# A change to a kernel

A Trainium2 kernel in raw Bass. Each change is traced through the code before it is run; then its result is given, and at the end why.

## The inputs

From the reference program:

~~~python
kernel_name = 'mk_gnn_resnorm_d4_gnn_r32_1eed57'
~~~

The reference program's inputs, by name, type and shape:

~~~text
x: float32 [50000, 128]
src: int32 [100000]
dst: int32 [100000]
L0_gnn_W1: float32 [128, 256]
L0_gnn_b1: float32 [256]
L0_gnn_W2: float32 [256, 128]
L0_gnn_b2: float32 [128]
L1_gnn_ws0: float32 [128, 256]
L1_gnn_wn0: float32 [128, 256]
L1_gnn_b0: float32 [256]
L1_gnn_ws1: float32 [256, 256]
L1_gnn_wn1: float32 [256, 256]
L1_gnn_b1: float32 [256]
L1_gnn_ws2: float32 [256, 128]
L1_gnn_wn2: float32 [256, 128]
L1_gnn_b2: float32 [128]
L2_gnn_W_msg: float32 [128, 128]
L2_gnn_b_msg: float32 [128]
L2_gnn_W_att: float32 [256, 1]
L2_gnn_b_att: float32 [1]
L2_gnn_W_ih: float32 [384, 128]
L2_gnn_b_ih: float32 [384]
L2_gnn_W_hh: float32 [384, 128]
L2_gnn_b_hh: float32 [384]
L2_gnn_gamma: float32 [128]
L2_gnn_beta: float32 [128]
L3_gnn_W_neigh: float32 [128, 128]
L3_gnn_b_neigh: float32 [128]
L3_gnn_W_self: float32 [128, 128]
L3_gnn_b_self: float32 [128]
~~~

## The kernel

This version passes the check below. Parts that the changes do not touch are left out, as marked.

~~~python
import math
from contextlib import ExitStack
import concourse.bass as bass
from concourse import mybir
F32 = mybir.dt.float32
F32R = mybir.dt.float32r
BF16 = mybir.dt.bfloat16
I32 = mybir.dt.int32
U32 = mybir.dt.uint32
ALU = mybir.AluOpType
ACT = mybir.ActivationFunctionType
AX_X = mybir.AxisListType.X
P = 128
# ... lines 14 to 17 left out
BLK = 4
GRP = BLK * P
T = -(-NODES // GRP)
NPAD = T * GRP
LAST = NODES - (T - 1) * GRP
LASTP = LAST // BLK
SG = 4
SGN = SG * GRP
NSG = -(-T // SG)
KL = 5
K = 1 + SG * (KL - 1)
SLOTS = NSG * K
CELLS_ALL = NSG * SG * KL
# ... lines 31 to 33 left out
EC = -(-EDGES // P)
TAIL = EDGES - (P - 1) * EC
FULL = EDGES // (P * P)
LEFT = EDGES - FULL * P * P
LEAD = 4
CW = 800
PER = GRP // P * 2
COLS = CW // PER
OFFS = 6
# ... lines 43 to 50 stand in the diff
PADV = 2000000
MW = D + 4
KEEP = 4
# ... lines 54 to 83 left out
PIECES = ((0, 6), (6, 14), (14, 24), (24, 36), (36, 50), (50, 64), (64, 82), (82, T))
# ... lines 85 to 119 left out
def group_of(table, t, b=BLK):
    v = table.rearrange("(t p b) f -> t p (b f)", p=P, b=b)
    return v[bass.ds(t, 1)].rearrange("o p f -> (o p) f")
def slab_of(table, t):
    return table[bass.ds(t, 1)].rearrange("o p f -> (o p) f")
def build_program(nc, x, src, dst, w1, b1, w2, b2, ws0, wn0, sb0, ws1, wn1, sb1, ws2, wn2, sb2,
# ... lines 126 to 133 left out
    t_x0 = dram("t_x0", (2 * NPAD, D))
# ... lines 135 to 157 left out
    inv_n = sb("inv_n", [P, T * BLK])
    selfinv_n = sb("selfinv_n", [P, T * BLK])
    iota = sb("iota", [P, GRP])
    ident = sb("ident", [P, P])
# ... lines 162 to 196 left out
    bank = [top.enter_context(nc.psum_tensor(f"bank{i}", [P, 512], F32)) for i in range(8)]
# ... lines 198 to 208 left out
        def sem(self, name):
            self.own_sems.append(nc.alloc_semaphore(f"{self.name}_{name}"))
            return self.own_sems[-1]
# ... lines 212 to 238 left out
    def sort_and_scale():
        with ExitStack() as ctx:
            ph = Phase(ctx, "so")
            tmp, sem = ph.tile, ph.sem
            BL = FULL + 1
            si, di, ni = (tmp(n, [P, BL, P], I32) for n in ("src_i", "dst_i", "next_i"))
            sf, df, nf = (tmp(n, [P, BL, P]) for n in ("src_f", "dst_f", "next_f"))
            ends = tmp("ends", [P, BL, P])
            coded, scrap = (t[:, :, :].bitcast(F32) for t in (si, di))
            seen, total = tmp("seen", [P, 5]), tmp("total", [P, 5])
            ones, zeros = tmp("ones", [P, P]), tmp("zeros", [P, 512], BF16)
            below, corner = tmp("below", [P, P]), tmp("corner", [P, P])
# ... lines 251 to 280 stand in the diff
            parted, started, ready = sem("parted"), sem("started"), sem("ready")
            picked, moved, judged, judgement = sem("picked"), sem("moved"), sem("judged"), sem("judgement")
            cummed, shifted, counted, rooted, inverted = (sem("cummed"), sem("shifted"), sem("counted"),
                                                          sem("rooted"), sem("inverted"))
            flipped, copied, kept_d = sem("flipped"), sem("copied"), sem("kept_d")
            loaded, scaled, stored = ph.sems("loaded", AHEAD), sem("scaled"), ph.sems("stored", AHEAD)
# ... lines 287 to 290 left out
            def by_block(tile):
                return tile[:, :].rearrange("p (j i) -> p j i", i=PER)
            def spread(small):
                return small[:, 0:COLS].rearrange("p (j o) -> p j o", o=1).broadcast_to([P, COLS, PER])
            def by_group(tile):
                return tile[:, :].rearrange("p (t b) -> p t b", b=BLK)
            @block.gpsimd
            def _(pool):
                pool.iota(idxi[:, :], pattern=[[1, GRP]], base=0, channel_multiplier=0).then_inc(made, 1)
                pool.iota(e_i[:, :], pattern=[[P, CW]], base=-LEAD * P, channel_multiplier=1).then_inc(made, 1)
                pool.iota(bound_i[:, :].rearrange("p (j i) -> p j i", i=PER), pattern=[[GRP, COLS], [0, PER]],
# ... lines 302 to 308 stand in the diff
                pool.memset(corner[:, :], 0.0).then_inc(made, 1)
                for k in range(KL):
                    pool.memset(low[:, k:k + 1], float(LOW[k])).then_inc(made, 1)
# ... lines 312 to 331 stand in the diff
                rest = LEFT // P
                for tile, e, off in ((si, src, 0), (di, dst, 0), (ni, dst, 1)):
                    sp.dma_start(tile[:, 0:FULL, :], e[off:off + many].rearrange("(b q p) -> q b p", q=P, p=P))\
                      .then_inc(got, 16)
                    sp.dma_start(tile[0:rest, FULL, :],
                                 e[off + many:off + many + rest * P].rearrange("(q p) -> q p", p=P))\
# ... lines 338 to 351 stand in the diff
                        load_rows(t - 2 + AHEAD)
                sp.wait_ge(copied, 2)
# ... lines 354 to 359 left out
            def _(pe):
                pe.wait_ge(made, MADE)
# ... lines 362 to 374 stand in the diff
                    pe.matmul(bank[2 + n][:, :], zeros[:, 0:P], zeros[:, :], start=True, stop=False,
                              skip_group_check=True)
                pe.wait_ge(parted, 1)
                pe.matmul(bank[0][:, 0:COLS], ones[:, :], part[:, :], start=True, stop=True).then_inc(started, 1)
# ... lines 379 to 414 left out
                pe.matmul(bank[0][:, 0:5], ones[:, :], seen[:, :], start=True, stop=True).then_inc(judgement, 1)
                pe.wait_ge(inverted, len(PIECES))
                for i, tile in enumerate((dinv_n, inv_n)):
                    for k in range(BLK):
                        last = pe.transpose(bank[2 + i][0:T, k * P:(k + 1) * P], by_group(tile)[:, :, k], ident[:, :])
# ... lines 420 to 426 stand in the diff
                    act.wait_ge(counted, i + 1)
                    a, b = PIECES[i]
                    act.activation(root[:, a:b, :], root[:, a:b, :], ACT.Sqrt).then_inc(rooted, 1)
                take_root(0)
                for t in range(T):
# ... lines 432 to 434 left out
                    act.wait_ge(loaded[t % AHEAD], t // AHEAD * 16 + 16)
# ... lines 436 to 444 left out
            def _(dve):
                steps = [0]
                def then(ins):
                    steps[0] += 1
                    ins.then_inc(chain, 1)
                    dve.wait_ge(chain, steps[0])
                flat = [t[:, :, :].rearrange("p b i -> p (b i)") for t in (si, di, ni, sf, df, nf, ends)]
                si_, di_, ni_, sf_, df_, nf_, ends_ = flat
                coded_, scrap_ = (t.rearrange("p b i -> p (b i)") for t in (coded, scrap))
# ... lines 454 to 457 left out
                dve.memset(bm_r[:, :, :], 0.0).then_inc(padded, 1)
                dve.memset(d_t[:, 0:LEAD], float(PADV))
# ... lines 460 to 526 stand in the diff
                then(dve.tensor_tensor(more[:, :], start[:, 2:COLS + 2], start[:, 1:COLS + 1], ALU.subtract))
                dve.tensor_tensor(by_block(a), by_block(above), spread(here), ALU.mult)
                then(dve.tensor_scalar(more[:, :], more[:, :], -float(GRP), 0.0, ALU.add, ALU.max))
                v = base[:, 1:COLS + 1].rearrange("p (g r) -> p g r", r=SG)
                w = more[:, :].rearrange("p (g r) -> p g r", r=SG)
                dve.tensor_tensor(by_block(c), by_block(rank), spread(start), ALU.subtract)
                then(dve.tensor_copy(v[:, :, 1], w[:, :, 0]))
                dve.tensor_tensor(c[:, :], c[:, :], a[:, :], ALU.subtract)
                then(dve.tensor_tensor(v[:, :, 2], v[:, :, 1], w[:, :, 1], ALU.add))
                then(dve.tensor_tensor(v[:, :, 3], v[:, :, 2], w[:, :, 2], ALU.add))
                dve.tensor_scalar(over[:, :], c[:, :], float(GRP), None, ALU.is_ge)
# ... lines 538 to 569 stand in the diff
                def upward(n, m):
                    return iota[:, 0:m].rearrange("p (o i) -> p o i", o=1).broadcast_to([P, n, m])
                def lay_values(j):
                    if j >= 2:
# ... lines 574 to 584 stand in the diff
                    dve.wait_ge(moved, LAST_ROUND[i] + 1)
                    t0, t1 = PIECES[i]
                    at = t0 * BLK % 256 * 2
# ... lines 588 to 593 stand in the diff
                def count_nodes(i):
                    dve.wait_ge(shifted, i + 1)
                    t0, t1 = PIECES[i]
                    dve.tensor_tensor(deg[:, t0:t1, 1:BLK], cum[:, t0 + 1:t1 + 1, 1:BLK],
# ... lines 598 to 612 stand in the diff
                    dve.tensor_tensor(parts[n % PARTS][:, :, 0:m],
                                      spot[:, LEAD + n * PACK:LEAD + n * PACK + m].rearrange("p (o c) -> p o c", o=1)
                                      .broadcast_to([P, P, m]), ramp[:, :, 0:m], ALU.is_equal).then_inc(picked, 1)
                    for i in range(len(PIECES) - 1):
# ... lines 617 to 619 left out
                            count_nodes(i)
                        if n == LAST_ROUND[i] + (3 if i < 3 else 4):
# ... lines 622 to 633 stand in the diff
                then(last)
                for what, lo, hi in ((sums[0], 0, 3 * P), (sums[1], 3 * P, CELLS_ALL)):
                    v = what[:, 0:(hi - lo) * 4].rearrange("p (s f) -> p s f", f=4)
                    dve.scalar_tensor_tensor(out=near[:, lo:hi], in0=v[:, :, 3], scalar=256.0,
                                             in1=v[:, :, 2], op0=ALU.mult, op1=ALU.add)
# ... lines 639 to 656 stand in the diff
                    a1 = 1 + r * (KL - 1)
                    dve.tensor_copy(placed(idx)[:, :, a1:a1 + KL - 1], by_four(node)[:, :, r, 0:KL - 1])
                    last = dve.tensor_copy(placed(dcol)[:, :, a1:a1 + KL - 1], by_four(near)[:, :, r, 0:KL - 1])
                then(last)
                then(dve.scalar_tensor_tensor(out=filled[:, :], in0=near[:, :], scalar=0.0, in1=filled[:, :],
                                              op0=ALU.is_ge, op1=ALU.mult))
                dve.tensor_reduce(seen[:, 3:4], filled[:, :], AX_X, ALU.add)
                then(dve.tensor_tensor(by_four(near)[:, :, :, KL - 1], by_four(near)[:, :, :, KL - 1],
                                       apart[:, :].rearrange("p (o r) -> p o r", o=1).broadcast_to([P, NSG, SG]),
                                       ALU.add))
                then(dve.tensor_tensor(by_four(near)[:, :, :, KL - 1], by_four(near)[:, :, :, KL - 1],
# ... lines 668 to 674 stand in the diff
                then(dve.tensor_copy(total[:, :], bank[0][:, 0:5]))
                dve.tensor_tensor(total[:, 0:1], total[:, 0:1], total[:, 1:2], ALU.add)
                dve.tensor_scalar(total[:, 4:5], total[:, 4:5], float(NODES), None, ALU.not_equal)
                dve.tensor_scalar(total[:, 3:4], total[:, 3:4], float(EDGES - NODES), None, ALU.not_equal)
                then(dve.tensor_scalar(total[:, 2:3], total[:, 2:3], float(NODES), None, ALU.not_equal))
# ... lines 680 to 702 left out
    class EdgeRows:
        def __init__(self, ph, table, width, split=False):
# ... lines 705 to 713 left out
            self.gathered = ph.sems("rows_gathered", 2 * SG)
# ... lines 715 to 892 left out
    def load(sp, q, to, what, loaded, free=None, slots=2):
        if free is not None and not (isinstance(q.t, int) and q.t < slots):
            wait_for(sp, free, q.t - (slots - 1))
        sp.dma_start(to, what).then_inc(loaded, 16)
    def store(sp, q, to, what, made, stored):
        wait_for(sp, made, q.t + 1)
        sp.dma_start(to, what).then_inc(stored[q.d % len(stored)], 16)
    def all_stored(sp, *stored):
        for sems in stored:
            for u, sem in enumerate(sems):
# ... lines 903 to 913 left out
    def general_slots():
        with ExitStack() as ctx:
            ph = Phase(ctx, "gs")
            row, spot = ph.tile("row", [P, SLOTS], I32), ph.tile("spot", [P, 1], I32)
            spot_f = ph.tile("spot_f", [P, 1])
            made, link = ph.sem("made"), ph.sem("link")
            block = ctx.enter_context(nc.Block())
            def by_slot(tile):
                return tile[:, :].rearrange("p (g k) -> p g k", k=K)
            @block.gpsimd
            def _(pool):
                pool.iota(by_slot(row)[:, :, 0:1], pattern=[[0, NSG], [0, 1]], base=0, channel_multiplier=1)\
                    .then_inc(made, 1)
                pool.iota(by_slot(row)[:, :, 1:K], pattern=[[SGN, NSG], [P, K - 1]], base=0,
                          channel_multiplier=1).then_inc(made, 1)
                pool.iota(spot[:, :], pattern=[[0, 1]], base=0, channel_multiplier=1).then_inc(made, 1)
            @block.vector
            def _(dve):
                dve.wait_ge(made, 3)
# ... lines 933 to 941 left out
                dve.memset(spot[:, :], 0).then_inc(link, 1)
                dve.wait_ge(link, 2)
    summed_for = []
    def general_sums(table, width, kind="rows"):
        JUNK = NPAD + P
        sums = sums_by_width[width]
        with ExitStack() as ctx:
            ph = Phase(ctx, f"sums{len(summed_for)}")
            summed_for.append(table)
            si, di = ph.tile("src", [P, EC], I32), ph.tile("dst", [P, EC], I32)
# ... lines 952 to 957 left out
            same, scrap = ph.tile("same", [P, P]), ph.tile("scrap", [P, P])
# ... lines 959 to 961 left out
            part = ph.tile("part", [P, width])
            degs = ph.tile("degs", [P, T, BLK])
            made, filled, got, link = ph.sem("made"), ph.sem("filled"), ph.sem("got"), ph.sem("link")
            spread, matched, gathered = ph.sem("spread"), ph.sem("matched"), ph.sem("gathered")
            aimed, weighed, summed = ph.sem("aimed"), ph.sem("weighed"), ph.sem("summed")
            parted, added, copied = ph.sem("parted"), ph.sem("added"), ph.sem("copied")
# ... lines 968 to 971 left out
            def _(sp):
                sp.wait_ge(filled, 1)
# ... lines 974 to 982 left out
                sp.dma_start(sums[NPAD:NPAD + P, 0:width], zero[:, 0:width]).then_inc(copied, 16)
                sp.dma_start(sums[JUNK:JUNK + P, 0:width], zero[:, 0:width]).then_inc(copied, 16)
                moves = T + 2
                if kind != "ones":
                    sp.dma_start(table[NPAD:2 * NPAD, :], table[0:NPAD, :]).then_inc(copied, 16)
# ... lines 988 to 998 left out
                else:
                    sp.wait_ge(copied, 16 * moves)
                    sp.dma_start(table[0:NPAD, :], sums[0:NPAD, 0:width]).then_inc(copied, 16)
                    sp.wait_ge(copied, 16 * (moves + 1))
            @block.gpsimd
            def _(pool):
                pool.iota(jrow[:, :], pattern=[[0, 1]], base=JUNK, channel_multiplier=1).then_inc(made, 1)
                pool.iota(nowhere[:, :], pattern=[[0, EC]], base=NPAD, channel_multiplier=1).then_inc(made, 1)
                pool.memset(before[:, :], 0.0).then_inc(made, 1)
                pool.memset(ones[:, :], 1.0).then_inc(made, 1)
                pool.memset(rows[:, :], 1.0 if kind == "ones" else 0.0).then_inc(made, 1)
                pool.memset(theirs[:, :], 0.0).then_inc(made, 1)
                pool.wait_ge(made, 6)
                pool.affine_select(out=before[:, :], in_=before[:, :], compare_op=ALU.is_ge, fill=1.0,
                                   base=0, pattern=[[1, P]], channel_multiplier=-1).then_inc(made, 1)
                pool.wait_ge(copied, 16 * (T + (3 if kind != "ones" else 2)))
                with pool.Fori(0, EC) as c:
                    wait_for(pool, aimed, c + 1)
                    if gathers:
                        pool.indirect_dma_start(
                            out=rows[:, :], out_offset=None, in_=table[0:NPAD, :],
                            in_offset=bass.IndirectOffsetOnAxis(ap=s_now[:, :], axis=0),
                            bounds_check=NPAD - 1, oob_is_err=False).then_inc(gathered, 16)
                    if gathers == 2:
                        pool.indirect_dma_start(
                            out=theirs[:, :], out_offset=None, in_=table[0:NPAD, :],
                            in_offset=bass.IndirectOffsetOnAxis(ap=d_now[:, :], axis=0),
                            bounds_check=NPAD - 1, oob_is_err=False).then_inc(gathered, 16)
                    wait_for(pool, parted, c + 1)
                    pool.indirect_dma_start(
                        out=sums, out_offset=bass.IndirectOffsetOnAxis(ap=to_now[:, :], axis=0),
                        in_=part[:, :], in_offset=None, compute_op=ALU.add).then_inc(added, 16)
            @block.tensor
            def _(pe):
                pe.wait_ge(made, 7)
# ... lines 1034 to 1047 left out
            def _(dve):
                dve.memset(zero[:, :], 0.0).then_inc(link, 1)
                dve.memset(si[:, :], NOWHERE)
                dve.wait_ge(made, 7)
                dve.tensor_copy(di[:, :], nowhere[:, :]).then_inc(link, 1)
                dve.tensor_copy(junk[:, :], jrow[:, :]).then_inc(link, 1)
                dve.wait_ge(link, 3)
                dve.memset(ahead[:, :], 0.0).then_inc(filled, 1)
                dve.wait_ge(got, 64)
                links = 7 + (3 if gathers == 2 else 0)
                with dve.Fori(0, EC) as c:
                    at = [0]
                    def then(ins):
                        at[0] += 1
                        ins.then_inc(link, 1)
                        dve.wait_ge(link, c * links + (3 + at[0]))
# ... lines 1064 to 1086 left out
                    dve.memset(scrap[:, 0:1], 0.0).then_inc(weighed, 1)
                    dve.wait_ge(summed, c + 1)
                    dve.tensor_copy(part[:, :], bank[1][:, 0:width]).then_inc(parted, 1)
    def scale_degrees():
        with ExitStack() as ctx:
            ph = Phase(ctx, "scl")
            deg = ph.tile("deg", [T, GRP])
# ... lines 1094 to 1096 left out
            got, rooted, made = ph.sem("got"), ph.sem("rooted"), ph.sem("made")
            turned, kept, link = ph.sem("turned"), ph.sem("kept"), ph.sem("link")
            block = ctx.enter_context(nc.Block())
            @block.sync
            def _(sp):
                sp.dma_start(deg[:, :], deg_d).then_inc(got, 16)
                sp.wait_ge(made, 2)
                sp.dma_start(dinv_d, root[:, :]).then_inc(kept, 16)
                sp.dma_start(inv_d, b[:, :]).then_inc(kept, 16)
                sp.wait_ge(kept, 32)
# ... lines 1107 to 1111 left out
            def _(pe):
                pe.wait_ge(made, 2)
# ... lines 1114 to 1117 left out
                last.then_inc(turned, 1)
            @block.vector
            def _(dve):
                steps = [0]
                def then(ins):
                    steps[0] += 1
                    ins.then_inc(link, 1)
                    dve.wait_ge(link, steps[0])
                dve.wait_ge(got, 16)
                dve.tensor_scalar(a[:, :], deg[:, :], 1.0, None, ALU.add).then_inc(rooted, 1)
# ... lines 1128 to 1133 left out
                dve.memset(bn_mv[:, :], 0.0).then_inc(made, 2)
# ... lines 1135 to 1142 left out
    def scale_x():
        with ExitStack() as ctx:
            ph = Phase(ctx, "sx")
            xin, xout = ph.pair("in", [P, GRP], n=4), ph.pair("out", [P, GRP], n=4)
# ... lines 1147 to 1173 left out
    def gcn_first():
        with ExitStack() as ctx:
            ph = Phase(ctx, "g1")
            e = EdgeRows(ph, t_x0, D, split=True)
            own_rows, xin = ph.pair("own", [P, GRP]), ph.pair("x", [P, GRP])
# ... lines 1179 to 1277 left out
    def gcn_second():
        with ExitStack() as ctx:
# ... lines 1280 to 1284 left out
            held, turned = ph.sem("held"), ph.sem("turned")
# ... lines 1286 to 1450 left out
    def sage_second():
        with ExitStack() as ctx:
# ... lines 1453 to 1455 left out
            xin = ph.pair("x", [P, GRP])
# ... lines 1457 to 1462 left out
            kept, added, rested = ph.sem("kept"), ph.sem("added"), ph.sem("rested")
# ... lines 1464 to 1575 left out
    def sage_third():
        with ExitStack() as ctx:
# ... lines 1578 to 1582 left out
            loaded, added, turned = ph.sems("loaded"), ph.sem("added"), ph.sem("turned")
# ... lines 1584 to 1698 left out
    def attend(kept):
        XS = 8
# ... lines 1701 to 1875 left out
    def batch_normed(kept):
        XS = 8
        with ExitStack() as ctx:
            ph = Phase(ctx, "bn")
            ln = PairedLayerNorm(ph)
            hin, xin = ph.pair("h", [P, GRP], n=XS), ph.pair("x", [P, GRP], n=XS)
            y, xout = ph.pair("y", [P, GRP], n=4), ph.pair("xout", [P, GRP], n=4)
            loaded_h, loaded_x = ph.sems("loaded_h", XS), ph.sems("loaded_x", XS)
            scaled, turned, stored = ph.sem("scaled"), ph.sem("turned"), ph.sems("stored", 4)
# ... lines 1885 to 2033 left out
    with top:
# ... lines 2035 to 2049 left out
        with nc.sbuf_tensor("kept", [P, -(-T // KEEP) * GRP], F32) as kept:
# ... lines 2051 to 2077 left out
~~~

## The check

Each version is built for the chip and then run in the instruction-level simulator with its race detector on. The run must end, and the outputs must be finite and agree with the reference within bounds. A version can fail by a data race, a semaphore race, a deadlock, NaN or inf, wrong values, a read of memory that it has not written, or a refusal by the build. The simulator fills memory that was never written with NaN and refuses most reads of bytes that still belong to an earlier tile. The race detector takes semaphore waits and drains, with what follows from them, as order. Queue order serves between TensorE's matmuls and transposes, except in the row-tile case below; on another engine it does not order a compute instruction's write after an earlier compute instruction's read, whatever the distance. It also counts as data races, when nothing orders them, two engines on one PSUM bank and 32-partition quadrant, reads included; two matmuls from different row tiles of one tiling mode into one bank and quadrant; and two Pool instructions in which different Q7 cores both read or both write the same 16 partitions, the cores being counted from each operand's start partition. A wait on an engine's compute instruction covers its earlier compute instructions. Most reads of SBUF or PSUM bytes last written under another tensor's name are refused, padding included.

## Change 1, to the kernel above

~~~diff
--- before.py
+++ after.py
@@ -43,8 +43,13 @@
 CELLS = 2 * BLK
 PACK = 16
 PIECE = 8 * PACK
-AHEAD = 11
+AHEAD = 29
+FRESH = 10
+SPENT = 12
 FAR = 1e6
+MID = 195
+JUDGE_ROUND = 2
+JUDGED_AT = 3
 PARTS = 3
 SELF = 1 << 22
 NOWHERE = 1 << 20
@@ -251,30 +256,40 @@
             idxi = tmp("iota_i", [P, GRP], I32)
             shift_i = tmp("shift_i", [P, PER], I32)
             e_f, bound, shift = tmp("edge_f", [P, CW]), tmp("bound", [P, CW]), tmp("shift", [P, PER])
+            since = tmp("since", [P, CW])
+            far_iota = tmp("far_iota", [P, CELLS])
             low, width, apart = tmp("low", [P, KL]), tmp("width", [P, KL]), tmp("apart", [P, SG])
             s_t, d_t = tmp("src_t", [P, CW]), tmp("dst_t", [P, CW])
             loop, d, rank = tmp("loop", [P, CW]), tmp("d", [P, CW]), tmp("rank", [P, CW])
             i1, i2, i3 = (tmp(f"int{i}", [P, CW], I32) for i in range(3))
-            e_i, bound_i, cell_i = i1, i2, i3
+            e_i, bound_i, since_i = i1, i2, i3
             a, b, c = (tmp(f"a{i}", [P, CW]) for i in range(3))
+            high_i, rest_i = c[:, :].bitcast(I32), tmp("rest_i", [P, CW], I32)
             above, over = tmp("above", [P, CW]), tmp("over", [P, CW])
             part, start = tmp("part", [P, COLS]), tmp("start", [P, COLS + 2])
             here, more, step = (tmp(n, [P, COLS]) for n in ("here", "more", "step"))
             base = tmp("base", [P, COLS + 1])
-            quad, cell = tmp("quad", [P, CW]), tmp("cell", [P, CW])
+            cell = tmp("cell", [P, CW])
             slot = e_f
             spot, ramp = tmp("spot", [P, CW], BF16), tmp("ramp", [P, P, PACK], BF16)
-            pack = [s_t, tmp("pack", [P, CW])]
+            pack, pack_e = [s_t, tmp("pack", [P, CW])], rest_i[:, :].bitcast(F32)
             hot, lit = tmp("hot", [P, PIECE, OFFS]), tmp("lit", [P, PIECE, CELLS])
             value = [tmp(f"value{u}", [P, PIECE, OFFS, 2]) for u in range(2)]
             count = [tmp(f"count{u}", [P, PIECE, CELLS]) for u in range(2)]
             parts = [tmp(f"parts{u}", [P, P, PACK], BF16) for u in range(PARTS)]
             filled, node, near = (tmp(n, [P, CELLS_ALL]) for n in ("filled", "node", "near"))
             spare = tmp("spare", [P, NSG])
+            lows_i = node[:, :].bitcast(I32)
             cum = tmp("cum", [P, T + 1, BLK])
             deg, root = tmp("deg", [P, T, BLK]), tmp("root", [P, T, BLK])
             rows = [t[:, :, :, :].rearrange("p c o f -> p (c o f)")[0:T, 0:GRP] for t in value]
-            xin = [tmp(f"x{u}", [P, GRP]) for u in range(AHEAD)]
+            spent = [t[:, 0:GRP] for t in (d, rank, a, b, c, above, over, loop, bound, since)] +\
+                    [t[:, 0:GRP].bitcast(F32) for t in (i1, i2)]
+            told = [t[:, :, :].rearrange("p b i -> p (b i)")[:, 0:GRP] for t in (sf, df, nf, ends)] +\
+                   [t[:, :, :].rearrange("p b i -> p (b i)")[:, 0:GRP].bitcast(F32) for t in (si, di, ni)]
+            xin = [tmp(f"x{u}", [P, GRP])[:, :] for u in range(FRESH)] + spent + told
+            assert len(spent) == SPENT and len(xin) == AHEAD
+            freed = sem("freed")
             made, padded, got, weighted = sem("made"), sem("padded"), sem("got"), sem("weights")
             chain, cast, marked = sem("chain"), sem("cast"), sem("marked")
             turned, kept, zeroed = sem("turned"), sem("kept"), sem("zeroed")
@@ -302,7 +317,14 @@
                           base=0, channel_multiplier=0).then_inc(made, 1)
                 pool.iota(shift_i[:, :], pattern=[[KL, PER]], base=24 - KL * LEAD, channel_multiplier=0)\
                     .then_inc(made, 1)
-                pool.iota(cell_i[:, :], pattern=[[1, CW]], base=20 - LEAD, channel_multiplier=0).then_inc(made, 1)
+                pool.iota(since_i[:, :].rearrange("p (j i) -> p j i", i=PER), pattern=[[GRP, COLS], [P, PER]],
+                          base=1 - GRP, channel_multiplier=1).then_inc(made, 1)
+                pool.iota(high_i.rearrange("p (k i) -> p k i", i=4), pattern=[[2, CW // 4], [0, 4]],
+                          base=-2 - MID, channel_multiplier=0).then_inc(made, 1)
+                pool.iota(rest_i[:, :].rearrange("p (k i) -> p k i", i=4), pattern=[[0, CW // 4], [P, 4]],
+                          base=-256, channel_multiplier=1).then_inc(made, 1)
+                pool.iota(lows_i.rearrange("p (g k) -> p g k", k=KL), pattern=[[GRP, CELLS_ALL // KL], [0, KL]],
+                          base=256, channel_multiplier=0).then_inc(made, 1)
                 pool.memset(zeros[:, :], 0.0).then_inc(made, 1)
                 pool.memset(ident[:, :], 0.0).then_inc(made, 1)
                 pool.memset(below[:, :], 0.0).then_inc(made, 1)
@@ -312,20 +334,20 @@
                     pool.memset(width[:, k:k + 1], float(WIDE[k])).then_inc(made, 1)
                 for r in range(SG):
                     pool.memset(apart[:, r:r + 1], float(SPARE * r + 1)).then_inc(made, 1)
-                pool.wait_ge(made, 9 + 2 * KL + SG)
+                pool.wait_ge(made, 12 + 2 * KL + SG)
                 for tile, base in ((ident, 0), (below, 1), (corner, 1 - P)):
                     pool.affine_select(out=tile[:, :], in_=tile[:, :], compare_op=ALU.not_equal, fill=1.0,
                                        base=base, pattern=[[-1, P]], channel_multiplier=1).then_inc(made, 1)
-            MADE = 12 + 2 * KL + SG
+            MADE = 15 + 2 * KL + SG
             @block.sync
             def _(sp):
                 def load_rows(t):
                     if t == T - 1:
-                        sp.dma_start(xin[t % AHEAD][0:LASTP, :],
+                        sp.dma_start(xin[t % AHEAD][0:LASTP],
                                      x[(T - 1) * GRP:NODES, :].rearrange("(p b) f -> p (b f)", b=BLK))\
                           .then_inc(loaded[t % AHEAD], 16)
                     else:
-                        sp.dma_start(xin[t % AHEAD][:, :], group_of(x[0:(T - 1) * GRP, :], t))\
+                        sp.dma_start(xin[t % AHEAD], group_of(x[0:(T - 1) * GRP, :], t))\
                           .then_inc(loaded[t % AHEAD], 16)
                 sp.wait_ge(padded, 2)
                 many = FULL * P * P
@@ -338,14 +360,21 @@
                       .then_inc(got, 16)
                     sp.dma_start(tile[rest:rest + 1, FULL, 0:LEFT - rest * P - off],
                                  e[off + many + rest * P:EDGES].rearrange("(o p) -> o p", o=1)).then_inc(got, 16)
-                for t in range(AHEAD):
+                for t in range(FRESH):
                     load_rows(t)
                 sp.wait_ge(padded, 4)
                 for to, what in loads:
                     sp.dma_start(to, what, allow_slow_non_contiguous=True).then_inc(weighted, 16)
+                sp.wait_ge(freed, 1)
+                for t in range(FRESH, FRESH + SPENT):
+                    load_rows(t)
                 for t in range(T):
+                    if t == JUDGED_AT:
+                        sp.wait_ge(freed, 2)
+                        for n in range(FRESH + SPENT, AHEAD):
+                            load_rows(n)
                     sp.wait_ge(scaled, t + 1)
-                    sp.dma_start(group_of(t_x0[0:NPAD, :], t), xin[t % AHEAD][:, :])\
+                    sp.dma_start(group_of(t_x0[0:NPAD, :], t), xin[t % AHEAD])\
                       .then_inc(stored[t % AHEAD], 16)
                     if 0 <= t - 2 < T - AHEAD:
                         sp.wait_ge(stored[(t - 2) % AHEAD], (t - 2) // AHEAD * 16 + 16)
@@ -362,13 +391,13 @@
                 for n in range(4):
                     pe.matmul(bank[4 + n][:, :], zeros[:, 0:P], zeros[:, :], start=True, stop=False,
                               skip_group_check=True)
+                pe.wait_ge(marked, 1)
+                for n in range(BL):
+                    last = pe.transpose(bank[2 + n // 4][:, n % 4 * P:(n % 4 + 1) * P], coded[:, n, :], ident[:, :])
+                last.then_inc(turned, 1)
                 pe.wait_ge(cast, 1)
                 for n in range(BL):
                     last = pe.transpose(bank[n // 4][:, n % 4 * P:(n % 4 + 1) * P], sf[:, n, :], ident[:, :])
-                last.then_inc(turned, 1)
-                pe.wait_ge(marked, 1)
-                for n in range(BL):
-                    last = pe.transpose(bank[2 + n // 4][:, n % 4 * P:(n % 4 + 1) * P], coded[:, n, :], ident[:, :])
                 last.then_inc(turned, 1)
                 pe.wait_ge(kept, 4)
                 for n in range(2):
@@ -420,7 +449,7 @@
                 last.then_inc(flipped, 1)
             @block.scalar
             def _(act):
-                act.wait_ge(turned, 1)
+                act.wait_ge(turned, 2)
                 act.activation(s_t[:, LEAD:LEAD + 512], bank[0][:, :], ACT.Copy).then_inc(kept, 1)
                 act.activation(s_t[:, LEAD + 512:CW], bank[1][:, 0:CW - LEAD - 512], ACT.Copy).then_inc(kept, 1)
                 def take_root(i):
@@ -460,67 +489,44 @@
                 dve.memset(s_t[:, 0:LEAD], 0.0)
                 dve.memset(start[:, :], 0.0)
                 dve.memset(base[:, :], 0.0)
-                dve.memset(cum[:, 0:1, :], 256.0)
+                dve.memset(cum[:, 0:1, :], -257.0 - 256.0 * MID)
                 dve.memset(ln_eps[:, :], LN_EPS)
                 then(dve.memset(ones[:, :], 1.0))
                 dve.wait_ge(made, MADE)
                 dve.tensor_copy(iota[:, :], idxi[:, :])
                 dve.tensor_copy(e_f[:, :], e_i[:, :])
                 dve.tensor_copy(bound[:, :], bound_i[:, :])
-                dve.tensor_scalar(cell_i[:, :], cell_i[:, :], 3, 2, ALU.logical_shift_right, ALU.logical_shift_left)
                 then(dve.tensor_scalar(shift_i[:, :], shift_i[:, :], 3, None, ALU.logical_shift_right))
-                dve.tensor_copy(cell[:, :], cell_i[:, :])
+                dve.tensor_copy(since[:, :], since_i[:, :])
                 then(dve.tensor_copy(shift[:, :], shift_i[:, :]))
-                dve.tensor_scalar(cell[:, :], cell[:, :], -1.0, 12.0 - FAR, ALU.mult, ALU.add)
+                dve.tensor_scalar(far_iota[:, :], iota[:, 0:CELLS], FAR, None, ALU.add)
                 then(dve.tensor_scalar(shift[:, :], shift[:, :], -1.0, 1.0, ALU.mult, ALU.add))
                 dve.tensor_copy(ramp[:, :, :], iota[:, 0:P].rearrange("p (i o) -> p i o", o=1)
                                 .broadcast_to([P, P, PACK]))
                 dve.wait_ge(got, 16 * 9)
                 dve.tensor_copy(df_, di_)
                 then(dve.tensor_copy(nf_, ni_))
+                then(dve.tensor_tensor(ends_, df_, nf_, ALU.not_equal))
+                dve.scalar_tensor_tensor(out=coded_, in0=ends_, scalar=float(SELF), in1=df_,
+                                         op0=ALU.mult, op1=ALU.add).then_inc(marked, 1)
                 dve.tensor_copy(sf_, si_).then_inc(cast, 1)
-                then(dve.tensor_tensor(ends_, df_, nf_, ALU.not_equal))
-                dve.scalar_tensor_tensor(out=coded_, in0=ends_, scalar=-float(SELF), in1=df_,
-                                         op0=ALU.mult, op1=ALU.add).then_inc(marked, 1)
-                dve.wait_ge(turned, 2)
+                dve.tensor_copy(a[:, :], high_i)
+                then(dve.tensor_copy(b[:, :], rest_i[:, :]))
+                then(dve.tensor_scalar(i2[:, :], b[:, :].bitcast(I32), 16, None, ALU.logical_shift_right))
+                then(dve.tensor_tensor(rest_i[:, :], i2[:, :], a[:, :].bitcast(I32), ALU.bitwise_or))
+                dve.wait_ge(turned, 1)
                 dve.tensor_copy(d_t[:, LEAD:LEAD + 512], bank[2][:, :]).then_inc(kept, 1)
                 then(dve.tensor_copy(d_t[:, LEAD + 512:CW], bank[3][:, 0:CW - LEAD - 512]))
-                then(dve.tensor_scalar(loop[:, :], d_t[:, :], 0.0, None, ALU.is_lt))
-                then(dve.scalar_tensor_tensor(out=d[:, :], in0=loop[:, :], scalar=float(SELF), in1=d_t[:, :],
+                dve.tensor_scalar(loop[:, :], d_t[:, :], float(SELF), None, ALU.is_ge).then_inc(kept, 1)
+                then(dve.scalar_tensor_tensor(out=a[:, :], in0=d_t[:, :], scalar=float(1 - SELF), in1=bound[:, :],
+                                              op0=ALU.add, op1=ALU.is_equal))
+                then(dve.tensor_tensor(a[:, :], a[:, :], since[:, :], ALU.mult))
+                dve.tensor_reduce(part[:, :], by_block(a), AX_X, ALU.add).then_inc(parted, 1)
+                dve.tensor_tensor(rank[:, :], e_f[:, :], d_t[:, :], ALU.subtract)
+                then(dve.scalar_tensor_tensor(out=d[:, :], in0=loop[:, :], scalar=-float(SELF), in1=d_t[:, :],
                                               op0=ALU.mult, op1=ALU.add))
-                dve.tensor_tensor(rank[:, :], e_f[:, :], d[:, :], ALU.subtract)
-                then(dve.tensor_copy(i1[:, :], d[:, :]))
-                dve.tensor_scalar(i2[:, :], i1[:, :], 2, None, ALU.logical_shift_right)
-                dve.tensor_scalar(i3[:, :], i1[:, :], BLK - 1, None, ALU.bitwise_and)
-                then(dve.tensor_scalar(i1[:, :], i1[:, :], GRP - 1, None, ALU.bitwise_and))
-                dve.tensor_copy(quad[:, :], i2[:, :])
-                dve.tensor_copy(b[:, :], i3[:, :])
-                then(dve.tensor_copy(a[:, :], i1[:, :]))
-                dve.tensor_tensor(cell[:, :], cell[:, :], b[:, :], ALU.add)
-                then(dve.scalar_tensor_tensor(out=a[:, :], in0=a[:, :], scalar=float(GRP - 1), in1=loop[:, :],
-                                              op0=ALU.is_equal, op1=ALU.mult))
-                then(dve.tensor_tensor(a[:, :], a[:, :], rank[:, :], ALU.mult))
-                dve.tensor_reduce(part[:, :], by_block(a), AX_X, ALU.add).then_inc(parted, 1)
-                dve.tensor_tensor(above[:, :], d[:, :], bound[:, :], ALU.is_ge).then_inc(kept, 1)
-                dve.wait_ge(kept, 4)
-                then(dve.scalar_tensor_tensor(out=c[:, :], in0=above[:, :], scalar=-float(GRP), in1=d[:, :],
-                                              op0=ALU.mult, op1=ALU.add))
-                then(dve.scalar_tensor_tensor(out=c[:, :], in0=c[:, :], scalar=float(GRP), in1=bound[:, :],
-                                              op0=ALU.add, op1=ALU.subtract))
-                then(dve.tensor_tensor(a[:, :], rank[:, :], c[:, :], ALU.subtract))
-                then(dve.tensor_tensor(a[:, :], a[:, :], loop[:, :], ALU.mult))
-                then(dve.tensor_tensor(c[:, :], c[:, :], a[:, :], ALU.add))
-                then(dve.tensor_scalar(c[:, :], c[:, :], 0.0, 65000.0, ALU.max, ALU.min))
-                for n, what in enumerate((s_t, c)):
-                    then(dve.tensor_copy(i1[:, :], what[:, :]))
-                    dve.tensor_scalar(i2[:, :], i1[:, :], 8, None, ALU.logical_shift_right)
-                    then(dve.tensor_scalar(i3[:, :], i1[:, :], 255, None, ALU.bitwise_and))
-                    dve.tensor_copy(a[:, :], i2[:, :])
-                    then(dve.tensor_copy(b[:, :], i3[:, :]))
-                    dve.tensor_scalar(a[:, :], a[:, :], 1.0, None, ALU.add)
-                    then(dve.tensor_scalar(i2[:, :], b[:, :].bitcast(I32), 16, None, ALU.logical_shift_right))
-                    then(dve.tensor_tensor(pack[n][:, :].bitcast(I32), i2[:, :], a[:, :].bitcast(I32),
-                                           ALU.bitwise_or))
+                dve.tensor_tensor(above[:, :], d[:, :], bound[:, :], ALU.is_ge)
+                then(dve.tensor_copy(i1[:, :], d_t[:, :]))
                 dve.wait_ge(started, 1)
                 then(dve.tensor_copy(start[:, 1:COLS + 1], bank[0][:, 0:COLS]))
                 dve.tensor_tensor(here[:, :], start[:, 1:COLS + 1], start[:, 0:COLS], ALU.subtract)
@@ -538,32 +544,40 @@
                 then(dve.tensor_tensor(step[:, :], base[:, 1:COLS + 1], base[:, 0:COLS], ALU.subtract))
                 then(dve.tensor_tensor(by_block(b), by_block(above), spread(step), ALU.mult))
                 then(dve.tensor_tensor(by_block(b), by_block(b), spread(base), ALU.add))
-                then(dve.scalar_tensor_tensor(out=b[:, :], in0=b[:, :], scalar=-float(GRP), in1=over[:, :],
-                                              op0=ALU.add, op1=ALU.mult))
+                dve.tensor_scalar(i2[:, :], i1[:, :], 2, None, ALU.logical_shift_right)
+                then(dve.tensor_tensor(b[:, :], b[:, :], over[:, :], ALU.mult))
+                dve.tensor_scalar(i3[:, :], i1[:, :], BLK - 1, None, ALU.bitwise_and)
                 then(dve.tensor_tensor(c[:, :], c[:, :], b[:, :], ALU.add))
-                then(dve.tensor_tensor(quad[:, :], quad[:, :], c[:, :], ALU.subtract))
-                then(dve.tensor_tensor(quad[:, :], quad[:, :], loop[:, :], ALU.mult))
-                then(dve.tensor_tensor(c[:, :], c[:, :], quad[:, :], ALU.add))
-                then(dve.tensor_copy(i1[:, :], c[:, :]))
-                dve.tensor_scalar(i2[:, :], i1[:, :], 7, None, ALU.logical_shift_right)
-                then(dve.tensor_scalar(i3[:, :], i1[:, :], P - 1, None, ALU.bitwise_and))
-                dve.tensor_copy(spot[:, :], i3[:, :])
-                then(dve.tensor_copy(a[:, :], i2[:, :]))
-                dve.scalar_tensor_tensor(out=cell[:, :], in0=a[:, :], scalar=float(BLK), in1=cell[:, :],
+                dve.tensor_copy(a[:, :], i2[:, :])
+                then(dve.tensor_copy(d[:, :], i3[:, :]))
+                dve.tensor_copy(i2[:, :], c[:, :])
+                then(dve.scalar_tensor_tensor(out=b[:, :], in0=a[:, :], scalar=float(SELF // BLK), in1=c[:, :],
+                                              op0=ALU.subtract, op1=ALU.max))
+                dve.tensor_scalar(i2[:, :], i2[:, :], 7, None, ALU.arith_shift_right)
+                then(dve.tensor_copy(i3[:, :], b[:, :]))
+                dve.tensor_copy(a[:, :], i2[:, :])
+                then(dve.tensor_scalar(i3[:, :], i3[:, :], P - 1, None, ALU.bitwise_and))
+                dve.scalar_tensor_tensor(out=by_block(b), in0=by_block(above), scalar=float(KL),
+                                         in1=shift[:, :].rearrange("p (o i) -> p o i", o=1)
+                                         .broadcast_to([P, COLS, PER]), op0=ALU.mult, op1=ALU.add)
+                then(dve.tensor_copy(spot[:, :], i3[:, :]))
+                dve.scalar_tensor_tensor(out=cell[:, :], in0=above[:, :], scalar=float(BLK), in1=d[:, :],
                                          op0=ALU.mult, op1=ALU.add)
-                then(dve.tensor_scalar(b[:, :], a[:, :], 0.0, FAR, ALU.min, ALU.mult))
-                then(dve.tensor_tensor(b[:, :], b[:, :], a[:, :], ALU.add))
-                dve.tensor_scalar(a[:, :], a[:, :], FAR, float(KL - 1), ALU.mult, ALU.add)
-                dve.scalar_tensor_tensor(out=cell[:, :], in0=loop[:, :], scalar=FAR, in1=cell[:, :],
-                                         op0=ALU.mult, op1=ALU.add)
-                then(dve.scalar_tensor_tensor(out=b[:, :], in0=above[:, :], scalar=float(KL), in1=b[:, :],
+                then(dve.tensor_tensor(slot[:, :], a[:, :], b[:, :], ALU.add))
+                then(dve.scalar_tensor_tensor(out=cell[:, :], in0=loop[:, :], scalar=FAR, in1=cell[:, :],
                                               op0=ALU.mult, op1=ALU.add))
-                then(dve.tensor_tensor(a[:, :], a[:, :], over[:, :], ALU.mult))
-                then(dve.tensor_tensor(b[:, :], b[:, :], a[:, :], ALU.add))
-                then(dve.tensor_tensor(by_block(b), by_block(b), shift[:, :].rearrange("p (o i) -> p o i", o=1)
-                                       .broadcast_to([P, COLS, PER]), ALU.add))
-                then(dve.scalar_tensor_tensor(out=slot[:, :], in0=loop[:, :], scalar=-FAR, in1=b[:, :],
-                                              op0=ALU.mult, op1=ALU.add))
+                dve.wait_ge(kept, 4)
+                then(dve.tensor_copy(i3[:, :], s_t[:, :]))
+                for n, numbers in enumerate((i3, i1)):
+                    dve.tensor_scalar(i2[:, :], numbers[:, :], 8, None, ALU.logical_shift_right)
+                    then(dve.tensor_scalar(numbers[:, :], numbers[:, :], 255, None, ALU.bitwise_and))
+                    dve.tensor_copy(a[:, :], i2[:, :])
+                    then(dve.tensor_copy(b[:, :], numbers[:, :]))
+                    dve.tensor_scalar(a[:, :], a[:, :], 1.0, None, ALU.add)
+                    then(dve.tensor_scalar(i2[:, :], b[:, :].bitcast(I32), 16, None, ALU.logical_shift_right))
+                    then(dve.tensor_tensor(pack[n][:, :].bitcast(I32), i2[:, :], a[:, :].bitcast(I32),
+                                           ALU.bitwise_or))
+                dve.memset(filled[:, 0:1], 0.0).then_inc(freed, 1)
                 def cols(tile, c0, n, m):
                     return tile[:, LEAD + c0:LEAD + c0 + n].rearrange("p (c o) -> p c o", o=1)\
                         .broadcast_to([P, n, m])
@@ -574,11 +588,13 @@
                         dve.wait_ge(moved, (j - 1) * PIECE // PACK)
                     c0, m = j * PIECE, min(PIECE, EC - j * PIECE)
                     dve.tensor_tensor(hot[:, 0:m, :], cols(slot, c0, m, OFFS), upward(m, OFFS), ALU.is_equal)
-                    then(dve.tensor_tensor(lit[:, 0:m, :], cols(cell, c0, m, CELLS), upward(m, CELLS), ALU.is_equal))
+                    then(dve.tensor_tensor(lit[:, 0:m, :], cols(cell, c0, m, CELLS),
+                                           far_iota[:, :].rearrange("p (o i) -> p o i", o=1)
+                                           .broadcast_to([P, m, CELLS]), ALU.is_equal))
                     for h in range(2):
                         dve.tensor_tensor(value[j % 2][:, 0:m, :, h], hot[:, 0:m, :], cols(pack[h], c0, m, OFFS),
                                           ALU.mult)
-                    then(dve.tensor_tensor(count[j % 2][:, 0:m, :], lit[:, 0:m, :], cols(pack[1], c0, m, CELLS),
+                    then(dve.tensor_tensor(count[j % 2][:, 0:m, :], lit[:, 0:m, :], cols(pack_e, c0, m, CELLS),
                                            ALU.mult))
                     dve.memset(filled[:, 0:1], 0.0).then_inc(ready, 1)
                 def add_ranks(i):
@@ -588,6 +604,7 @@
                     v = bank[2 + t0 * BLK // 256][:, at:at + (t1 - t0) * BLK * 2]\
                         .rearrange("p (t b f) -> p t b f", b=BLK, f=2)
                     here = cum[:, t0 + 1:t1 + 1, :]
+                    dve.tensor_scalar(by_group(inv_n)[:, t0:t1, :], v[:, :, :, 1], 0.0, None, ALU.not_equal)
                     then(dve.tensor_copy(here, v[:, :, :, 1]))
                     dve.scalar_tensor_tensor(out=here, in0=here, scalar=256.0, in1=v[:, :, :, 0],
                                              op0=ALU.mult, op1=ALU.add).then_inc(cummed, 1)
@@ -598,15 +615,29 @@
                                       cum[:, t0 + 1:t1 + 1, 0:BLK - 1], ALU.subtract)
                     then(dve.tensor_tensor(deg[:, t0:t1, 0], cum[:, t0 + 1:t1 + 1, 0], bank[1][:, t0:t1],
                                            ALU.subtract))
-                    then(dve.tensor_scalar(deg[:, t0:t1, :], deg[:, t0:t1, :], 1.0, 1.0, ALU.add, ALU.max))
+                    then(dve.tensor_scalar(deg[:, t0:t1, :], deg[:, t0:t1, :], 1.0, None, ALU.max))
                     dve.tensor_scalar(root[:, t0:t1, :], deg[:, t0:t1, :], 1.0, None, ALU.add).then_inc(counted, 1)
                 def invert_roots(i):
                     dve.wait_ge(rooted, i + 1)
                     t0, t1 = PIECES[i]
                     dve.reciprocal(by_group(dinv_n)[:, t0:t1, :], root[:, t0:t1, :]).then_inc(inverted, 1)
+                def by_slot(tile):
+                    return tile[:, :].rearrange("p (g k) -> p g k", k=KL)
+                def table(tile):
+                    return tile[:, :].rearrange("p (o k) -> p o k", o=1).broadcast_to([P, CELLS_ALL // KL, KL])
+                def judge_order():
+                    dve.tensor_reduce(seen[:, 2:3], ends_, AX_X, ALU.add)
+                    then(dve.tensor_tensor(scrap_, sf_, df_, ALU.not_equal))
+                    then(dve.tensor_tensor(scrap_, scrap_, ends_, ALU.mult))
+                    then(dve.tensor_reduce(seen[:, 1:2], scrap_, AX_X, ALU.add))
+                    then(dve.tensor_tensor(scrap_, nf_, df_, ALU.is_lt))
+                    then(dve.tensor_reduce(seen[:, 0:1], scrap_, AX_X, ALU.add))
+                    dve.memset(filled[:, 0:1], 0.0).then_inc(freed, 1)
                 for n in range(ROUNDS):
                     if n * PACK % PIECE == 0:
                         lay_values(n * PACK // PIECE)
+                    if n == JUDGE_ROUND:
+                        judge_order()
                     if n >= PARTS:
                         dve.wait_ge(moved, n - PARTS + 1)
                     m = min(PACK, EC - n * PACK)
@@ -622,12 +653,9 @@
                             invert_roots(i)
                 add_ranks(len(PIECES) - 1)
                 count_nodes(len(PIECES) - 1)
-                dve.tensor_reduce(seen[:, 2:3], ends_, AX_X, ALU.add)
-                then(dve.tensor_tensor(scrap_, sf_, df_, ALU.not_equal))
-                then(dve.tensor_tensor(scrap_, scrap_, ends_, ALU.mult))
-                then(dve.tensor_reduce(seen[:, 1:2], scrap_, AX_X, ALU.add))
-                then(dve.tensor_tensor(scrap_, nf_, df_, ALU.is_lt))
-                then(dve.tensor_reduce(seen[:, 0:1], scrap_, AX_X, ALU.add))
+                lows = lit[:, :, :].rearrange("p c o -> p (c o)")[:, 0:CELLS_ALL]
+                dve.tensor_copy(lows, lows_i)
+                then(dve.tensor_tensor(by_slot(lows), by_slot(lows), table(low), ALU.add))
                 sums = [t[:, :, :, :].rearrange("p c o f -> p (c o f)")[:, 0:3 * 4 * P] for t in value]
                 for n in range(4):
                     last = dve.tensor_copy(sums[n // 3][:, n % 3 * 4 * P:(n % 3 + 1) * 4 * P], bank[4 + n][:, :])
@@ -639,18 +667,13 @@
                     last = dve.scalar_tensor_tensor(out=node[:, lo:hi], in0=v[:, :, 1], scalar=256.0,
                                                     in1=v[:, :, 0], op0=ALU.mult, op1=ALU.add)
                 then(last)
-                def by_slot(tile):
-                    return tile[:, :].rearrange("p (g k) -> p g k", k=KL)
                 def by_four(tile):
                     return tile[:, :].rearrange("p (g r k) -> p g r k", r=SG, k=KL)
                 def placed(tile):
                     return tile[:, :].rearrange("p (g k) -> p g k", k=K)
-                def table(tile):
-                    return tile[:, :].rearrange("p (o k) -> p o k", o=1).broadcast_to([P, CELLS_ALL // KL, KL])
-                dve.tensor_scalar(near[:, :], near[:, :], 256.0, None, ALU.subtract)
+                dve.tensor_tensor(near[:, :], near[:, :], lows, ALU.subtract)
                 then(dve.tensor_scalar(node[:, :], node[:, :], 256.0, 0.0, ALU.subtract, ALU.max))
-                dve.tensor_reduce(spare[:, :], by_four(node)[:, :, :, KL - 1], AX_X, ALU.add)
-                then(dve.tensor_tensor(by_slot(near), by_slot(near), table(low), ALU.subtract))
+                then(dve.tensor_reduce(spare[:, :], by_four(node)[:, :, :, KL - 1], AX_X, ALU.add))
                 dve.tensor_copy(placed(idx)[:, :, 0], spare[:, :])
                 dve.tensor_tensor(by_slot(filled), by_slot(near), table(width), ALU.is_lt)
                 for r in range(SG):
@@ -668,7 +691,6 @@
                                        by_four(filled)[:, :, :, KL - 1], ALU.mult))
                 then(dve.tensor_reduce(spare[:, :], by_four(near)[:, :, :, KL - 1], AX_X, ALU.add))
                 dve.tensor_scalar(placed(dcol)[:, :, 0], spare[:, :], 1.0, None, ALU.subtract)
-                then(dve.tensor_scalar(by_group(inv_n), cum[:, 1:T + 1, :], 0.0, None, ALU.is_gt))
                 dve.tensor_reduce(seen[:, 4:5], inv_n[:, :], AX_X, ALU.add)\
                    .then_inc(judged, 1)
                 dve.wait_ge(judgement, 1)
~~~

### Trace

1. The hunks in order.
 - Constants: AHEAD 11→29, with new FRESH 10, SPENT 12, MID, JUDGE_ROUND 2 and JUDGED_AT 3.
 - Tiles: `since`, `far_iota` and `rest_i` are added and `quad` goes. `high_i` aliases `c`, `lows_i` aliases `node`, and `pack_e` aliases `rest_i`. `xin` becomes 10 fresh tiles, 12 spent ones and 7 told ones. `freed` is a new semaphore.
 - Pool: four iotas replace one, and `MADE` rises by 3.
 - SP: row loads are staged behind `freed` 1 and 2.
 - PE: the transposes of `coded` (banks 2, 3) now precede those of `sf` (banks 0, 1).
 - ACT: waits `turned` 2.
 - DVE prologue: `coded_` and `sf_` change order, and `part`, `loop` and `d` are reformulated.
 - DVE middle: `slot`, `cell`, `spot` and the packs are reformulated.
 - Rounds: `far_iota` and `pack_e` are used; `inv_n` is written in `add_ranks`; the judging sums move to round 2.
 - Tail: `lows` replaces the subtraction of 256 and the low table.

2. Slot count and space. FRESH + SPENT + 7 = 29. `spent` lists d, rank, a, b, c, above, over, loop, bound, since (10) plus i1, i2, which makes 12, so the assertion holds. Growth per partition is 3200 (`since`) + 32 (`far_iota`) + 3200 (`rest_i`) − 3200 (`quad`) − 2048 (one x tile) = 1184 bytes. The base total is in left-out lines and cannot be formed.

3. Pool counts. The iotas are idxi, e_i, bound_i, shift_i, since, high, rest and lows: 8. The memsets zeros, ident, below and corner make 12, then 2·KL + SG, which matches `pool.wait_ge(made, 12 + 2 * KL + SG)`. Three affine_selects give 15, matching `MADE`. DVE and PE wait on `MADE` before reading any of these.

4. Do the two semaphores reordered on PE still match? The last `coded` transpose gives `turned` 1 and the last `sf` transpose gives 2. DVE waits 1 and copies banks 2, 3; ACT waits 2 and copies banks 0, 1. `kept` gets two from ACT, one from the first `d_t` copy and one from the `loop` instruction, which follows a `then` on the second copy. `pe.wait_ge(kept, 4)` needs all four before the zero matmuls on banks 2 and 3. No engine pair meets on a bank here.

5. What do the reordered DVE lines read? The prologue is now
 `then(dve.tensor_tensor(ends_, df_, nf_, ALU.not_equal))`,
 `dve.scalar_tensor_tensor(out=coded_, in0=ends_, ... in1=df_, ...).then_inc(marked, 1)`,
 `dve.tensor_copy(sf_, si_).then_inc(cast, 1)`.
 The printed, unchanged line `coded, scrap = (t[:, :, :].bitcast(F32) for t in (si, di))` pairs `coded` with `si`. Both `coded_` and `si_` are flattened views of the same [P, BL, P] tile. So the coded write replaces every source index, and the next DVE instruction reads those very bytes as I32.

6. Was there an order before, and is there one now? Before, `tensor_copy(sf_, si_)` came first, `then(... ends_ ...)` waited on `chain`, and only after that was `coded_` written; that wait covered the read. Now the write is issued with `then_inc(marked, 1)`, a semaphore on which only PE waits. The copy follows on DVE with no `chain` wait between the two. The Trainium skill's VectorE page states that the drain between DVE operations does not make a same-engine read after write safe, and that a semaphore is needed (or an intervening operation); here neither is present. The access is a write followed by an unordered read of the whole `si` tile.

7. Could an alias save it? `sf_` is its own tile and `si_` comes from `flat` over `si`. Lines 454 to 457 are left out, so a rebinding there is unseen, but both names are bound in printed lines just above. As printed, the hazard is met once, on every run, with no data-dependent branch.

8. The values too. Suppose the two instructions do run in order. `si` then holds the float bits of d or d + 4194304. For d = 5 with an end flag, 4194309.0 is bit pattern about 0x4A80000A, so the I32→F32 copy puts about 1.25e9 in `sf`. The packed source `s_t` is then wrong, and `judge_order` compares `sf_` with `df_` and counts mismatches. What follows the judgement is in left-out lines (a general path exists), so final values cannot be fixed from the print. They would be finite; the race does not depend on them.

9. The reformulated `part`. `since` at (j, i, p) is 512j + 128i + p − 511. With e = 1024j + 128i + p − 512 and d = 512j − 1, e − d gives the same number. The test `d_t + (1 − SELF) == bound` selects end-marked d = bound − 1. PADV = 2000000 is below SELF = 4194304, so padding is not taken as an end. All are exact in fp32.

10. Row buffers. `freed` 1 follows the last `then` of the pack loop, so reads of d, rank, a, b, c, i1, i2 and the rest are done. PE's reads of `sf` and `coded` precede `turned`, and DVE's waits on `turned` 1 and `kept` 4 stand before `freed` 1. `freed` 2 follows the chained `scrap_` reduction, so sf, df, nf, ends, si, di and ni are idle by then.
 - First trip: slots 0 to 9 load at once.
 - t = 2: `load_rows(29)` goes to slot 0 after `stored[0]` reaches 16.
 - t = 3: slots 22 to 28 are loaded after `freed` 2, which DVE gives in round 2 without any SP store. No cycle appears.
 - Late trip: slot (t mod 29) reloads only after its store.

11. Remaining places, briefly. `lows_i` sits in `node`, written by Pool before `MADE` and copied into `lit` before `node` is rewritten; thens stand between. `pack_e` reads `rest_i`, which is complete after a `then` and is not in `spent`. `far_iota` is written before its first use, with many waits between.

12. Weighing. The new access that does not close is the copy from `si` directly behind the write of `coded`, which lives in `si`. It is unordered on every schedule and comes early in the first phase, before any wrong number could reach an output. The forecast is a data race on `si` between two VectorE instructions. Wrong values stand second, since even in order the source indices are lost.

Verdict before the run: it fails with a data race (chance of passing: 4 in 100).

### Result

The version failed with a data race.

~~~text
RaceCondition: Single-core race (core 0)
READ(so_src_i) without proper synchronization with prior op WRITE(so_src_i) which is DVE instruction #25, but this READ is only synchronized with DVE instructions through #24.
Prior Instruction I-2852 : DVE TensorScalarPtr wait:S[so_chain]>=6 out=[dt.float32@so_src_i_set:[[896, 128], [1, 896]]] in=[dt.float32@so_ends_set:[[896, 128], [1, 896]], 4194304, dt.float32@so_dst_f_set:[[896, 128], [1, 896]]] op0=AluOpType.mult reverse0=False op1=AluOpType.add reverse1=False apply_transpose=False is_tensor_scalar_addr=False is_scalar_tensor_tensor=True is_tensor_tensor_scan=False negate_second_output=False  update:S[so_marked]++1
Current Instruction I-2853 : DVE TensorCopy out=[dt.float32@so_src_f_set:[[896, 128], [1, 896]]] in=[dt.int32@so_src_i_set:[[896, 128], [1, 896]]]  update:S[so_cast]++1
~~~

## Trying a fix

Steps 5 and 6 already found this. The WRITE(so_src_i), DVE instruction #25, is the coded_ write; the READ is the copy into so_src_f, ordered only through #24. Giving coded the di tile, already read by a chained copy, cures it and keeps the new order; scrap takes si.

~~~diff
--- before.py
+++ after.py
@@ -250,5 +250,5 @@
             sf, df, nf = (tmp(n, [P, BL, P]) for n in ("src_f", "dst_f", "next_f"))
             ends = tmp("ends", [P, BL, P])
-            coded, scrap = (t[:, :, :].bitcast(F32) for t in (si, di))
+            coded, scrap = (t[:, :, :].bitcast(F32) for t in (di, si))
             seen, total = tmp("seen", [P, 5]), tmp("total", [P, 5])
             ones, zeros = tmp("ones", [P, P]), tmp("zeros", [P, 512], BF16)
~~~

The chain wait after the nf_ copy covers the df_ copy from di, so coded_ may overwrite di while sf_ still reads intact source indices. The first scrap_ write into si comes in round 2, after many chain waits. Both tiles have one shape, so space and counts stay. PE's read of coded precedes turned, hence freed. The remaining risk is the reformulated slot and count arithmetic, which the race hid, and left-out uses of the two names. Chance of passing: 84 in 100.

The patched version failed with a data race.

~~~text
RaceCondition: Single-core race (core 0)
READ(so_lit) without proper synchronization with prior op WRITE(so_lit) which is DVE instruction #249, but this READ is only synchronized with DVE instructions through #247.
Prior Instruction I-3231 : DVE TensorCopy out=[dt.float32@so_lit_set:[[1024, 128], [1, 500]]] in=[dt.int32@so_node_set:[[500, 128], [1, 500]]] 
Current Instruction I-3232 : DVE TensorTensor out=[dt.float32@so_lit_set:[[1024, 128], [1, 500]]] in=[dt.float32@so_lit_set:[[1024, 128], [1, 500]], dt.float32@so_low_set:[[5, 128], [0, 100], [1, 5]]] op=AluOpType.add  update:S[so_chain]++1
  F
~~~

### A second try, on top of the first

The first fault is gone: the message no longer names so_src_i, and the run got on to the tail, where a second fault that it hid now shows. The message, cut after the update, pairs WRITE(so_lit), DVE instruction #249, with a READ ordered only through #247. The write is dve.tensor_copy(lows, lows_i), 500 converted values into lit. The next line, the tensor_tensor that adds table(low), reads those 500 values at once. Its own then only adds a wait behind it, and none stands before it. The change set this off by adding the two lines with the first one unchained. A repair can put a chain wait between them; wrapping the copy in then gives it. The printed lines after it, up to the judging, wait before each dependent read of near, node, spare or filled.

~~~diff
--- before.py
+++ after.py
@@ -655,5 +655,5 @@
                 count_nodes(len(PIECES) - 1)
                 lows = lit[:, :, :].rearrange("p c o -> p (c o)")[:, 0:CELLS_ALL]
-                dve.tensor_copy(lows, lows_i)
+                then(dve.tensor_copy(lows, lows_i))
                 then(dve.tensor_tensor(by_slot(lows), by_slot(lows), table(low), ALU.add))
                 sums = [t[:, :, :, :].rearrange("p c o f -> p (c o f)")[:, 0:3 * 4 * P] for t in value]
~~~

With then, DVE waits on chain for the copy before the addition reads lit. The helper counts its own steps, so later chain waits stay matched, and no space is added. The wait depends only on DVE's own instruction, so it cannot close a cycle. What remains open is the numeric result of near and node after the new offsets, and row buffers in left-out lines; the offsets agree with the printed iotas, so passing is likelier. Chance of passing: 86 in 100.

The patched version passed the check.

The run confirms both hunks together, values included; the run of the first try had already shown the swap to end the race on `si`. The patch cures both faults and gives up no part of the change. For the race on `si` alone, moving the `sf_` copy before the `coded_` write, with a wait on that copy between them, would also serve (not run). "already read by a chained copy" is loose to falsehood: the `df_` copy reads `di` unchained, and the chained `nf_` copy behind it covers it. The patched version was not run on a chip.

## Why change 1 failed

Queue order does not order a read after a write on VectorE. The check's race detector applies this, and the Trainium skill's VectorE page gives it for the chip: the drain does not make such a read safe without a semaphore or an intervening operation. Before the change, the copy into `sf_` came first, and the chained `ends_` instruction covered its read before `coded_` was written.

The second fault falls under the same rule: the converted values in `lows` need a wait on the copy before the in-place add reads them. Before the change no such pair existed; the low table was subtracted from `near` after a chained instruction.

A chip does not guarantee the order either. The skill's measured stale reads are of a `[P,1]` scalar operand and of a copy of a tile's tail, not of a whole tile as here. By the code, even perfect order gives `sf` the bits of `coded`, taken as integers, instead of source indices (not run).

The trace in hindsight. Steps 5 and 6 decided it. Step 12's "The new access that does not close" is false in the singular: `dve.tensor_copy(lows, lows_i)` is followed at once by an add that reads `lows`, so two accesses do not close. Step 11 passed this by; its "thens stand between" holds for the later write of `node`, not for that pair. The patched version has the wait. The numbers recount correctly: 1184 bytes, 12 and 15 for `made`, 0x4A80000A, 512j + 128i + p − 511. Step 7's doubt about left-out lines is settled by `so_src_i` in both instructions. Step 8's "They would be finite" rested on left-out lines and is not run.

To carry over. When VectorE instructions are reordered or added, resolve every bitcast alias to its tile, then check that a wait or an explicit drain covering the earlier access stands before each read of bytes just written and each write over bytes just written, and in most cases before a write over bytes just read; and look on for a second bare pair after the first is found.
